# A change to a kernel

A Trainium2 kernel in raw Bass. Each change is traced through the code before it is run; then its result is given, and at the end why.

## The inputs

From the reference program:

~~~python
kernel_name = 'mk_adj_preln_d2_adj_r2_4ba3f4'
_drawn_inputs = setup_inputs
def setup_inputs(seed: int=0):
    np.random.seed(seed)
    _w = jnp.asarray
    def _rec_inputs():
        import jax
        import jax.numpy as jnp
        _gk = jax.random.key(seed)
        x = -0.0005207 + 1.001 * jax.random.normal(jax.random.fold_in(_gk, 1), (4096, 128), jnp.float32)
        _a = jax.random.bernoulli(jax.random.fold_in(_gk, 2), 0.000488281, (4096, 4096))
        adj = _a.astype(jnp.int32)
        return (x, adj)
    x, adj = _rec_inputs()
    def _L0_gnn_setup():
        import jax, jax.numpy as jnp
        import numpy as np
        N, IN_DIM, OUT_DIM = (4096, 128, 128)
        NEG_INF = -1000000000.0
        key = jax.random.key(seed)
        k1, k2, k3, k4 = jax.random.split(key, 4)
        X = jax.random.normal(k1, (N, IN_DIM), dtype=jnp.float32)
        A = jax.random.randint(k2, (N, N), 0, 2).astype(jnp.int32)
        W_fc = jax.random.normal(k3, (IN_DIM, OUT_DIM), dtype=jnp.float32) * (1.0 / np.sqrt(IN_DIM))
        b_fc = jnp.zeros((OUT_DIM,), dtype=jnp.float32)
        w_att = jax.random.normal(k4, (2 * OUT_DIM,), dtype=jnp.float32) * (1.0 / np.sqrt(2 * OUT_DIM))
        b_att = jnp.zeros((), dtype=jnp.float32)
        return {'X': X, 'A': A, 'W_fc': W_fc, 'b_fc': b_fc, 'w_att': w_att, 'b_att': b_att}
    _L0_gnn_all = _L0_gnn_setup()
    _L0_gnn_in = {k: v for k, v in _L0_gnn_all.items() if k in ('W_fc', 'b_fc', 'w_att', 'b_att')}
    del _L0_gnn_all
    def _L1_gnn_setup():
        import jax, jax.numpy as jnp
        import numpy as np
        NUM_HEADS = 4
        ALPHA = 0.2
        NEG_INF = -9000000000000000.0
        LN_EPS = 1e-05
        key = jax.random.key(seed)
        k_x, k_adj, k_W, k_a, k_g, k_b = jax.random.split(key, 6)
        N, Fin, Fout = (2048, 128, 128)
        head_dim = Fout // NUM_HEADS
        x = jax.random.normal(k_x, (N, Fin), dtype=jnp.float32)
        adj = jax.random.randint(k_adj, (N, N), 0, 2, dtype=jnp.int32)
        lim_W = 1.414 * np.sqrt(6.0 / (Fin + Fout))
        W = jax.random.uniform(k_W, (Fin, Fout), jnp.float32, -lim_W, lim_W)
        lim_a = 1.414 * np.sqrt(6.0 / (2 * head_dim + 1))
        a = jax.random.uniform(k_a, (2 * head_dim, 1), jnp.float32, -lim_a, lim_a)
        gamma = jax.random.normal(k_g, (Fout,), dtype=jnp.float32) * 0.1 + 1.0
        beta = jax.random.normal(k_b, (Fout,), dtype=jnp.float32) * 0.1
        return {'x': x, 'adj': adj, 'W': W, 'a': a, 'gamma': gamma, 'beta': beta}
    _L1_gnn_all = _L1_gnn_setup()
    _L1_gnn_in = {k: v for k, v in _L1_gnn_all.items() if k in ('W', 'a', 'gamma', 'beta')}
    del _L1_gnn_all
    return {'x': x, 'adj': adj, 'L0_gnn_W_fc': _L0_gnn_in['W_fc'], 'L0_gnn_b_fc': _L0_gnn_in['b_fc'], 'L0_gnn_w_att': _L0_gnn_in['w_att'], 'L0_gnn_b_att': _L0_gnn_in['b_att'], 'L1_gnn_W': _L1_gnn_in['W'], 'L1_gnn_a': _L1_gnn_in['a'], 'L1_gnn_gamma': _L1_gnn_in['gamma'], 'L1_gnn_beta': _L1_gnn_in['beta']}
def setup_inputs(seed=0):
    import zlib
    import numpy as np
    out = dict(_drawn_inputs(seed))
    spreads = {'L0_gnn_b_fc': (0.0, 0.1)}
    factors = {}
    for name, (base, spread) in spreads.items():
        noise = np.random.default_rng([zlib.crc32(name.encode()), seed]).standard_normal(out[name].shape)
        drawn = base * np.exp(spread * noise) if base else spread * noise
        out[name] = jnp.asarray(drawn.astype(out[name].dtype))
    for name, factor in factors.items():
        out[name] = (out[name] * factor).astype(out[name].dtype)
    return out
~~~

## The kernel

This version passes the check below. Parts that the changes do not touch are left out, as marked.

~~~python
import concourse.bass as bass
from concourse import mybir
from contextlib import ExitStack
def gnn_two_layers(nc, x, adj, w_fc, b_fc, w_att, b_att, w1, a1, gamma, beta, out):
    f32 = mybir.dt.float32
    bf16 = mybir.dt.bfloat16
    f16 = mybir.dt.float16
    f8 = mybir.dt.float8e4
    i32 = mybir.dt.int32
    u32 = mybir.dt.uint32
    u16 = mybir.dt.uint16
    i8 = mybir.dt.int8
    u8 = mybir.dt.uint8
    ALU = mybir.AluOpType
    ACT = mybir.ActivationFunctionType
    AX = mybir.AxisListType.X
    N, D = x.shape
    P = 128
    NB = N // P
    NT = NB // 2
    HEADS = 4
    DH = D // HEADS
    C0 = D + 1
    W0 = 3 * C0 + 1
    C1 = DH + 1
    W1 = 3 * C1
    E0, E1 = D + 2, D + 2 * HEADS
    HALF = N // 2
    GB = NB // 2
    EPS = 1e-5
    SLOPE = 0.2
    ONE = 56
    KEEP = -ONE / 128.0
    KEEP_HALVES, KEEP_SIGNS = -KEEP * 257 * 0xB0, -KEEP * 257 * 0xB8
    BANK = 512
# ... lines 36 to 38 left out
    x1_dram = nc.dram_tensor("x1_rows", (P, NT, 2 * D), f32, kind="Internal").ap()
    si_dram = nc.dram_tensor("si_rows", (HEADS * NB, P), f32, kind="Internal").ap()
    ctx = ExitStack()
    with ctx:
        def sb(name, shape, dt):
            return ctx.enter_context(nc.sbuf_tensor(name, shape, dt))
        def sem(name):
            return ctx.enter_context(nc.semaphore(name))
        def part(arena, at, shape, dt):
            size = mybir.dt.size(dt)
            n = size
            for k in shape:
                n *= k
            v = arena[:, at:at + n].bitcast(dt)
            if len(shape) == 2:
                v = v.rearrange("p (a b) -> p a b", b=shape[1])
            if len(shape) == 3:
                v = v.rearrange("p (a b c) -> p a b c", b=shape[1], c=shape[2])
            if len(shape) == 4:
                v = v.rearrange("p (a b c d) -> p a b c d", b=shape[1], c=shape[2], d=shape[3])
            return v
# ... lines 60 to 67 left out
        mask_words = [part(arena_a, 32768 + q * 2048, [HALF // 2], f16) for q in range(4)]
        srow = [part(arena_a, g * 8192, [HALF], f32) for g in range(2)]
        RING, FAR_RING = 5, 3
        PRODS = 4
        V0_BYTES = NB * W0 * 2
        arena_b = sb("arena_b", [P, V0_BYTES + GB * DH * 4], u8)
        v0 = part(arena_b, 0, [NB, W0], bf16)
# ... lines 75 to 81 left out
        PAIRS = NT // 2
        TAKEN_PAIRS = (2, 4, 6)
        CH = 4
        NCH = NB // CH
        GROUPS = 2 * NB + 2 * len(TAKEN_PAIRS)
        group_at = [c * 2 * CH + 2 * len([jj for jj in TAKEN_PAIRS if jj < c]) for c in range(NCH)]
        v1 = part(arena_b, 0, [GROUPS, 3, C1], bf16)
        v1_bytes = GROUPS * W1 * 2
        res_bytes = GB * 2 * C1 * 4
        res = part(arena_b, v1_bytes, [GB, 2, C1], f32)
        xb = part(arena_b, V0_BYTES, [2, 2, D], f32)
# ... lines 93 to 101 left out
        arena_d = sb("arena_d", [P, 2 * E0 * 4], u8)
        wx0 = part(arena_d, 0, [E0], f32)
        bias0 = part(arena_d, E0 * 4, [E0], f32)
        ac = part(arena_d, 0, [HEADS, 2, NB], f32)
        ident = sb("ident", [P, P], f32)
        ident_h = sb("ident_h", [P, P], f16)
        ones = sb("ones", [P, P], f32)
        wx1_hsum0 = sb("wx1_hsum0", [P, E1 + D], f32)
        wx1, hsum0 = wx1_hsum0[:, 0:E1], wx1_hsum0[:, E1:E1 + D]
        hsum1 = sb("hsum1", [P, HEADS, C1], f32)
        gam_bet = sb("gam_bet", [P, 2 * CH * C1], f32)
        gam, bet = gam_bet[:, 0:D], gam_bet[:, D:2 * D]
        agg_prod = sb("agg_prod", [P, 2 * CH * C1], f32)
        agg = agg_prod[:, 0:2 * C0].rearrange("p (k c) -> p k c", k=2)
        cent_hT = sb("cent_hT", [P, 4, D], f32)
        cent, hT = cent_hT[:, 0:2, :], cent_hT[:, 2:4, :]
        prods = [v.rearrange("p (j b c) -> p j b c", b=2, c=C1)
                 for v in (gam_bet[:, :], agg_prod[:, :], wx1_hsum0[:, 0:2 * CH * C1],
                           cent_hT[:, :, :].rearrange("p k d -> p (k d)")[:, 0:2 * CH * C1])]
        stats = sb("stats", [P, 2, 6], f32)
        mv = sb("mv", [P, NB, 2], f32)
        std = sb("std", [P, NB], f32)
# ... lines 124 to 126 left out
        lone = sb("lone", [P, NB], f32)
        fac = sb("fac", [P, NB], f32)
        wj = sb("wj", [P, NB], f32)
        small = sb("small", [P, 16], f32)
# ... lines 131 to 137 left out
        t_c = hT[:, 0, :].rearrange("p (h b) -> p h b", b=NB)
        si_flat = [part(arena_d, 4 * D, [HEADS * GB], f32),
                   agg[:, :, :].rearrange("p k c -> p (k c)")[:, 0:HEADS * GB]]
        siT = [part(arena_d, 0, [P], f32)[0:HEADS * GB, :], hT[0:HEADS * GB, 1, :]]
        ps = ctx.enter_context(nc.psum_tensor("ps", [P, 8 * BANK], f32))
        ps_words = [ps[:, k * BANK:(k + 1) * BANK].bitcast(f16) for k in range(2)]
        ps_codes = [ps[:, k * BANK:(k + 1) * BANK].bitcast(u16) for k in range(2)]
# ... lines 145 to 156 left out
        X_LOADS = 4
# ... lines 158 to 213 left out
        exps_made = sem("exps_made")
        siT_made = sem("siT_made")
# ... lines 216 to 222 left out
        rest_used = sem("rest_used")
        bank_done = sem("bank_done")
        bank_read = sem("bank_read")
        v1_made = sem("v1_made")
        v1_prod = sem("v1_prod")
        v1_hi = sem("v1_hi")
        v1_rest = sem("v1_rest")
        v1_mid = sem("v1_mid")
        v1_taken = sem("v1_taken")
        fin_steps = sem("fin_steps")
        head_out = sem("head_out")
        o_stats = sem("o_stats")
        o_aggr = sem("o_aggr")
# ... lines 236 to 246 left out
        NU = NT
        BANKS = 8
        EPI = 7
        DVE_Q = (1, 2, 3)
        DVE_PAIRS = (2, 3, 4, 5, 6, 7)
        DVE_CMPS = len(DVE_PAIRS)
        FIN_STEPS = 7
        FARS = NU - len(TAKEN_PAIRS)
        OG = 4
        NOG = NB // OG
        VECTOR_GROUPS, POOL_GROUPS, SHARED_GROUPS = (NOG // 2, NOG // 2 + 1), (NOG - 1,), (NOG - 2,)
# ... lines 258 to 266 left out
        def flat(ap):
            return ap.rearrange("p a c -> p (a c)")
# ... lines 269 to 271 left out
        def wait_value(eng, signal, value):
            eng.wait_ge(signal, value).then_inc(waits_passed, 1)
        def mean_variance(dve, raw, done, first, count, steps):
# ... lines 275 to 280 left out
            dve.wait_ge(done, steps + 3)
            nc.vector.tensor_scalar(mean, total, 0.5, None, ALU.mult).then_inc(done, 1)
            nc.vector.tensor_tensor(gap2, gap, gap, ALU.mult).then_inc(done, 1)
            nc.vector.tensor_scalar(var, var, 1.0 / D, None, ALU.mult).then_inc(done, 1)
            dve.wait_ge(done, steps + 6)
            nc.vector.scalar_tensor_tensor(out=var, in0=gap2, scalar=0.25, in1=var,
                                           op0=ALU.mult, op1=ALU.add).then_inc(done, 1)
        V1_STARTS = {c - 4: (0, c) for c in range(5, NCH)}
        for h in range(1, HEADS):
            for c in range(NCH):
                V1_STARTS[(2 * h - 1) * PAIRS + 3 + c] = (h, c)
        def taken(u):
            return u % 2 == 1 and u % NU // 2 in TAKEN_PAIRS
        far_order = [u for u in range(HEADS * 2 * NU) if not taken(u)]
        far_place = {u: n for n, u in enumerate(far_order)}
        def fars_until(u):
            return len([v for v in far_order if v <= u])
        def far_slot(u):
            return far_place[u] % FAR_RING
        def v1_chunk(h, c):
            js = slice(c * CH, (c + 1) * CH)
            prod4 = prods[(h * NCH + c) % PRODS]
            dst = v1[:, group_at[c]:group_at[c] + 2 * CH]
            return prod4, prod4.rearrange("p j b c -> p (j b) c"), dst, js
        def v1_product(dve, h, c):
            prod4, _, _, js = v1_chunk(h, c)
            m = h * NCH + c
            if m >= PRODS:
                dve.wait_ge(v1_made, m - PRODS + 1)
            elif m == PRODS - 1:
                dve.wait_ge(exps_made, 4)
            bd_h = bd[:, h, js, :]
            nc.vector.tensor_copy(prod4[:, :, :, DH], bd_h)
            rows = hx[:, js, h * DH:(h + 1) * DH]
            nc.vector.tensor_tensor(prod4[:, :, :, 0:DH], rows.unsqueeze(2).to_broadcast([P, CH, 2, DH]),
                                    bd_h.unsqueeze(3).to_broadcast([P, CH, 2, DH]), ALU.mult)\
                .then_inc(v1_prod, 1)
        def v1_first_rest(dve, h, c):
            _, prod, dst, _ = v1_chunk(h, c)
            dve.wait_ge(v1_hi, h * NCH + c + 1)
            nc.vector.tensor_tensor(prod, prod, dst[:, :, 0, :], ALU.subtract).then_inc(v1_rest, 1)
        def v1_low(dve, h, c):
            _, prod, dst, _ = v1_chunk(h, c)
            dve.wait_ge(v1_mid, h * NCH + c + 1)
            nc.vector.tensor_tensor(dst[:, :, 2, :], prod, dst[:, :, 1, :], ALU.subtract).then_inc(v1_made, 1)
            if c in TAKEN_PAIRS:
                dve.wait_ge(v1_made, h * NCH + c + 1)
                at = group_at[c]
                nc.vector.tensor_scalar(v1[:, at + 2 * CH:at + 2 * CH + 2], v1[:, at + 5:at + 9:2],
                                        -1.0, None, ALU.mult).then_inc(v1_taken, 1)
        def v1_high(act, h, c):
            _, prod, dst, _ = v1_chunk(h, c)
            act.wait_ge(v1_prod, h * NCH + c + 1)
            if h > 0:
                act.wait_ge(rest_used, (h - 1) * (2 * NU) + NU + (c + 1) * (CH // 2) + 2)
            nc.scalar.activation(dst[:, :, 0, :], prod, ACT.Copy).then_inc(v1_hi, 1)
        def v1_middle(act, h, c):
            _, prod, dst, _ = v1_chunk(h, c)
            act.wait_ge(v1_rest, h * NCH + c + 1)
            nc.scalar.activation(dst[:, :, 1, :], prod, ACT.Copy).then_inc(v1_mid, 1)
        def o_rows(n):
            return hx[:, n * OG:(n + 1) * OG, 0:D]
        def o_x1_rows(n):
            return o_x1_half[n // (NOG // 2)][:, n % (NOG // 2) * OG:(n % (NOG // 2) + 1) * OG, :]
        block = ctx.enter_context(nc.Block())
        @block.sync
        def _(sp):
# ... lines 348 to 382 left out
            def rows(h, g):
                sp.dma_start(srow[g], si_v[h, g].partition_broadcast(P)).then_inc(srow_in[g], 16)
# ... lines 385 to 395 left out
            with sp.Fori(1, HEADS) as h:
                for g in range(2):
                    wait_value(sp, cmp_act, h * (2 * NU) + (g + 1 - 2) * NU)
                    wait_value(sp, cmp_dve, h * (2 * DVE_CMPS) + (g + 1 - 2) * DVE_CMPS)
                    rows(h, g)
            sp.wait_ge(v1_made, HEADS * NCH)
            for to, vector in ((gam, gamma), (bet, beta)):
                sp.dma_start(to, vector.partition_broadcast(P)).then_inc(gb_in, 16)
            for u in range(2):
                sp.wait_ge(x1_stored[u], 16 * (NT // 2))
            for g in range(2):
                sp.wait_ge(cmp_act, (2 * HEADS - 1 + g) * NU)
                sp.wait_ge(cmp_dve, (2 * HEADS - 1 + g) * DVE_CMPS)
                sp.dma_start(o_x1_half[g].rearrange("p (t q) d -> p t (q d)", q=2),
# ... lines 410 to 426 left out
        def _(pool):
# ... lines 428 to 436 left out
            def add_to_colsum(B, k):
                nc.gpsimd.tensor_tensor(colsum[:, :], colsum[:, :], row(hx, B, slice(0, D)), ALU.add)\
                    .then_inc(colsum_steps, 1)
                wait_value(pool, colsum_steps, k)
# ... lines 441 to 454 left out
            nc.gpsimd.memset(colsum[:, :], 0.0).then_inc(colsum_steps, 1)
            pool.wait_ge(colsum_steps, NB + 2)
            def sums(s):
                wait_value(pool, h1_made, s * 2 + 2)
                for k in range(2):
                    add_to_colsum(s * 2 + k, s * 2 + (k + NB + 3))
            with pool.Fori(0, NT) as s:
                sums(s)
            pool.wait_ge(gb_in, 32)
            for n in range(NOG):
                if n % (NOG // 2) == 0:
                    pool.wait_ge(o_x1[n // (NOG // 2)], 16)
                nc.gpsimd.tensor_tensor(o_x1_rows(n), o_x1_rows(n),
                                        bet[:, :].unsqueeze(1).to_broadcast([P, OG, D]), ALU.add)\
                    .then_inc(o_xbeta, 1)
            pool.wait_ge(o_xbeta, NOG)
            for k, n in enumerate((*range(NOG // 2), *POOL_GROUPS)):
                pool.wait_ge(o_norm, k + 1)
# ... lines 473 to 477 left out
        def _(act):
# ... lines 479 to 570 left out
            def compare_unit(h, g, jj, k):
                u = h * (2 * NU) + g * NU + jj * 2 + k
                act.wait_ge(q_made, 2)
                if u >= RING:
                    act.wait_ge(q_used, u - RING + 3)
                    if not taken(u - RING):
                        act.wait_ge(rest_made, fars_until(u - RING) + 2)
                both = k == 0 or jj not in DVE_PAIRS
                for p in range(2 if both else 1):
                    last = nc.scalar.activation(
                        near_i8[u % RING][:, :, p], srow[g], ACT.Sign, scale=-1.0,
                        bias=nsj[:, h, jj * 4 + 2 * k + p:jj * 4 + 2 * k + p + 1])
                last.then_inc(cmp_act, 1)
# ... lines 584 to 587 left out
            for k, slope in enumerate((1.0, SLOPE)):
                nc.scalar.activation(bd[:, :, :, k], t_a, ACT.Exp, scale=slope).then_inc(exps_made, 1)
            copy_si(1)
            act.wait_ge(si_out[0], 16)
            act.wait_ge(aexp_in, 2)
            for k, t_k in enumerate((t_b, t_c)):
                nc.scalar.activation(ac[:, :, k, :], t_k, ACT.Exp).then_inc(exps_made, 1)
            for c in range(1, 4):
                v1_high(act, 0, c)
            compare_unit(0, 0, 0, 1)
            for c in range(1, 4):
                v1_middle(act, 0, c)
            v1_high(act, 0, 4)
            v1_middle(act, 0, 4)
            for h in range(HEADS):
                for g in range(2):
                    if h + g > 0:
                        act.wait_ge(srow_in[g], h * 16 + 16)
                    for jj in range(PAIRS):
                        at = (2 * h + g) * PAIRS + jj
                        if at > 0:
                            compare_unit(h, g, jj, 0)
                        if at - 4 in V1_STARTS:
                            v1_middle(act, *V1_STARTS[at - 4])
                        if at - 2 in V1_STARTS:
                            v1_high(act, *V1_STARTS[at - 2])
                        if at > 0:
                            compare_unit(h, g, jj, 1)
            for g in range(2):
                blk = slice(g * GB, (g + 1) * GB)
                act.wait_ge(o_aggr, 7 * (g + 1))
                nc.scalar.activation(std[:, blk], mv[:, blk, 1], ACT.Sqrt, bias=eps[:, :]).then_inc(o_std, 1)
# ... lines 620 to 626 left out
        def _(dve):
# ... lines 628 to 841 left out
            def compare_last(h, g, jj):
                u = h * (2 * NU) + g * NU + jj * 2 + 1
                if u >= RING:
                    dve.wait_ge(q_used, u - RING + 3)
                    if not taken(u - RING):
                        dve.wait_ge(rest_made, fars_until(u - RING) + 2)
                nc.vector.tensor_scalar(near_i8[u % RING][:, :, 1], srow[g], nsj[:, h, jj * 4 + 3:jj * 4 + 4],
                                        float(ONE), ALU.is_gt, ALU.mult).then_inc(cmp_dve, 1)
            def keep_near(h, g, jj, k):
                u = h * (2 * NU) + g * NU + jj * 2 + k
                dve.wait_ge(cmp_act, u + 1)
                if k == 1 and jj in DVE_PAIRS:
                    dve.wait_ge(cmp_dve, (2 * h + g) * DVE_CMPS + DVE_PAIRS.index(jj) + 1)
                nc.vector.tensor_tensor(near_u32[u % RING], near_u32[u % RING], adjacency(g, jj, k),
                                        ALU.bitwise_and).then_inc(q_made, 1)
            def keep_far(h, g, jj, k):
                u = h * (2 * NU) + g * NU + jj * 2 + k
                if taken(u):
                    return
                dve.wait_ge(q_made, u + 3)
                if far_place[u] >= FAR_RING:
                    dve.wait_ge(rest_used, far_order[far_place[u] - FAR_RING] + 3)
                nc.vector.tensor_tensor(far_u32[far_slot(u)], near_u32[u % RING], adjacency(g, jj, k), ALU.bitwise_xor)\
                    .then_inc(rest_made, 1)
            def sums(h, g):
                if h + g > 0:
                    dve.wait_ge(head_out, h * 2 + g)
                for n in range(BANKS):
                    if n < BANKS - 1:
                        dve.wait_ge(bank_done, h * (2 * BANKS - 2) + g * (BANKS - 1) + n + 1)
                    else:
                        dve.wait_ge(rest_used, h * (2 * NU) + (g + 1) * NU + 2)
                    nc.vector.tensor_reduce(
                        res[:, 2 * n:2 * n + 2].rearrange("p a b c -> p (a b) c"),
                        ps_acc[:, n, 0:4 * W1].rearrange("p (a s c) -> p a c s", s=3, c=C1), AX, ALU.add)\
                        .then_inc(bank_read, 1)
            near, far = res[:, :, 0, :], res[:, :, 1, :]
            head_den, head_rden = wsum[:, 0:GB], wsum[:, GB:NB]
            def fin_done(w, n):
                dve.wait_ge(fin_steps, w * FIN_STEPS + n)
            def fin_near(h, g):
                dve.wait_ge(bank_read, (2 * h + g + 2) * BANKS)
                dve.wait_ge(exps_made, 4)
                nc.vector.tensor_tensor(near, near, ac[:, h, 0, g * GB:(g + 1) * GB].unsqueeze(2)
                                        .to_broadcast([P, GB, C1]), ALU.mult).then_inc(fin_steps, 1)
            def fin_far(h, g):
                nc.vector.tensor_tensor(far, far, ac[:, h, 1, g * GB:(g + 1) * GB].unsqueeze(2)
                                        .to_broadcast([P, GB, C1]), ALU.mult).then_inc(fin_steps, 1)
            def fin_both(h, g):
                fin_done(2 * h + g, 2)
                nc.vector.tensor_tensor(near, near, far, ALU.add).then_inc(fin_steps, 1)
            def fin_den(h, g):
                fin_done(2 * h + g, 3)
                nc.vector.scalar_tensor_tensor(out=head_den, in0=lone[:, g * GB:(g + 1) * GB], scalar=float(N),
                                               in1=near[:, :, DH], op0=ALU.mult, op1=ALU.add)\
                    .then_inc(fin_steps, 1)
            def fin_lone(h, g):
                nc.vector.tensor_tensor(far[:, :, 0:DH], lone[:, g * GB:(g + 1) * GB].unsqueeze(2)
                                        .to_broadcast([P, GB, DH]),
                                        hsum1[:, h:h + 1, 0:DH].to_broadcast([P, GB, DH]), ALU.mult)\
                    .then_inc(fin_steps, 1)
            def fin_reciprocal(h, g):
                fin_done(2 * h + g, 5)
                nc.vector.reciprocal(head_rden, head_den).then_inc(fin_steps, 1)
            def fin_add_lone(h, g):
                nc.vector.tensor_tensor(near[:, :, 0:DH], near[:, :, 0:DH], far[:, :, 0:DH], ALU.add)\
                    .then_inc(fin_steps, 1)
            def fin_rows(h, g):
                fin_done(2 * h + g, 7)
                dve.wait_ge(v1_prod, (h + 1) * NCH)
                nc.vector.tensor_tensor(hx[:, g * GB:(g + 1) * GB, h * DH:(h + 1) * DH], near[:, :, 0:DH],
                                        head_rden.unsqueeze(2).to_broadcast([P, GB, DH]), ALU.mult)\
                    .then_inc(head_out, 1)
            def first_chunk():
                dve.wait_ge(exps_made, 2)
                v1_product(dve, 0, 0)
                _, prod, dst, _ = v1_chunk(0, 0)
                dve.wait_ge(v1_prod, 1)
                nc.vector.tensor_copy(dst[:, :, 0, :], prod).then_inc(v1_hi, 1)
                v1_first_rest(dve, 0, 0)
                dve.wait_ge(v1_rest, 1)
                nc.vector.tensor_copy(dst[:, :, 1, :], prod).then_inc(v1_mid, 1)
                v1_low(dve, 0, 0)
                for c in range(1, 5):
                    v1_product(dve, 0, c)
            def pair(h, g, jj):
                at = (2 * h + g) * PAIRS + jj
                before = ((h, 0) if g else (h - 1, 1)) if h + g > 0 else None
                if jj == 0:
                    dve.wait_ge(srow_in[g], h * 16 + 16)
                if jj in DVE_PAIRS:
                    compare_last(h, g, jj)
                keep_near(h, g, jj, 0)
                if before and jj == 1:
                    fin_near(*before)
                if before and jj == 2:
                    fin_both(*before)
                if before and jj == 3:
                    fin_add_lone(*before)
                if at == 0:
                    first_chunk()
                keep_near(h, g, jj, 1)
                if at == 0:
                    dve.wait_ge(x1_stored[1], 16 * (NT // 2))
                if before and jj == 0:
                    sums(*before)
                if at == 0:
                    for c in range(1, 4):
                        v1_first_rest(dve, 0, c)
                if at - 2 in V1_STARTS:
                    v1_first_rest(dve, *V1_STARTS[at - 2])
                keep_far(h, g, jj, 0)
                if before and jj == 1:
                    fin_far(*before)
                if before and jj == 2:
                    fin_den(*before)
                    fin_lone(*before)
                if at == 0:
                    for c in range(1, 4):
                        v1_low(dve, 0, c)
                    v1_first_rest(dve, 0, 4)
                if at == 1:
                    v1_low(dve, 0, 4)
                if at - 4 in V1_STARTS:
                    v1_low(dve, *V1_STARTS[at - 4])
                if at in V1_STARTS:
                    v1_product(dve, *V1_STARTS[at])
                keep_far(h, g, jj, 1)
                if before and jj == 2:
                    fin_reciprocal(*before)
                if before and jj == 3:
                    fin_rows(*before)
            def statistics(g):
                for n in range(GB):
                    last = nc.vector.bn_stats(o_raw[:, n, :], hx[:, g * GB + n, 0:D])
                last.then_inc(o_stats, 1)
                dve.wait_ge(o_stats, g + 1)
                mean_variance(dve, o_raw, o_aggr, g * GB, GB, 7 * g)
            def scales(g):
                blk = slice(g * GB, (g + 1) * GB)
                dve.wait_ge(o_std, g + 1)
                nc.vector.reciprocal(rstd[:, blk], std[:, blk]).then_inc(o_rstd, 1)
                dve.wait_ge(o_rstd, g + 1)
                nc.vector.scalar_tensor_tensor(out=o_bias[:, blk], in0=mv[:, blk, 0], scalar=-1.0,
                                               in1=rstd[:, blk], op0=ALU.mult, op1=ALU.mult)\
                    .then_inc(o_bias_made, 1)
            H = HEADS - 1
            for h in range(HEADS):
                for g in range(2):
                    for jj in range(PAIRS):
                        pair(h, g, jj)
                        if (h, g, jj) == (H, 1, 4):
                            dve.wait_ge(head_out, 2 * HEADS - 1)
                            statistics(0)
                        if (h, g, jj) == (H, 1, 6):
                            scales(0)
            sums(H, 1)
            fin_near(H, 1)
            fin_far(H, 1)
            fin_both(H, 1)
            fin_den(H, 1)
            fin_lone(H, 1)
            fin_reciprocal(H, 1)
            fin_add_lone(H, 1)
            fin_rows(H, 1)
            dve.wait_ge(head_out, 2 * HEADS)
            statistics(1)
            scales(1)
# ... lines 1010 to 1031 left out
        def _(pe):
# ... lines 1033 to 1140 left out
            pe.wait_ge(siT_made, 1)
            def multiply(h, g, jj, far, k, p, n):
                apart = k == 1 and jj in TAKEN_PAIRS
                group = group_at[jj] + 4 * k + 2 * p
                bank = n // 2
                at = (n % 2) * 2 * W1
                first = bool(jj == 0 and not far and k == 0 and p == 0 and n % 2 == 0)
                final = bool(jj == PAIRS - 1 and far and k == 1 and p == 1 and n % 2 == 1)
                if apart and far:
                    stationary = adj_f8[:, 2 * jj + 1, g * HALF + n * P:g * HALF + (n + 1) * P, p]
                else:
                    u = (2 * h + g) * NU + 2 * jj + k
                    stationary = (far_f8[far_slot(u)] if far else near_f8[u % RING])[:, n * P:(n + 1) * P, p]
                if apart and not far:
                    step = 4 - p
                    moving = v1[:, group:group + 2 * step].rearrange("q (a e) s c -> q a e (s c)", e=step)[:, :, 0]
                    to = ps_acc[:, bank, at:at + 2 * W1].rearrange("q (a c) -> q a c", a=2)
                else:
                    moving = v1[:, group + far].rearrange("q s c -> q (s c)")
                    to = ps_acc[:, bank, at + far * W1:at + far * W1 + W1]
                return nc.tensor.matmul(to, stationary, moving, start=first, stop=final, skip_group_check=True)
            for h in range(HEADS):
                for g in range(2):
                    for jj in range(PAIRS):
                        u = h * (2 * NU) + g * NU + 2 * jj
                        if g == 0:
                            pe.wait_ge(v1_made, h * NCH + jj + 1)
                            if jj in TAKEN_PAIRS:
                                pe.wait_ge(v1_taken, h * len(TAKEN_PAIRS) + TAKEN_PAIRS.index(jj) + 1)
                        if jj == 0:
                            pe.wait_ge(q_made, u + 4)
# ... lines 1172 to 1211 left out
_INS = ['x', 'adj', 'L0_gnn_W_fc', 'L0_gnn_b_fc', 'L0_gnn_w_att', 'L0_gnn_b_att',
        'L1_gnn_W', 'L1_gnn_a', 'L1_gnn_gamma', 'L1_gnn_beta']
_OUTS = [((4096, 128), 'float32')]
def kernel(**inputs):
# ... lines 1216 to 1221 left out
    for name in _INS:
# ... lines 1223 to 1226 left out
        args.append(nc.dram_tensor(f"in_{name}_dram", a.shape, _mybir.dt.from_np(a.dtype), kind="ExternalInput").ap())
    for i, (shape, dtype) in enumerate(_OUTS):
        dt = _mybir.dt.from_np(_np.dtype(dtype))
        args.append(nc.dram_tensor(f"out_{i}_dram", shape, dt, kind="ExternalOutput").ap())
# ... lines 1231 to 1235 left out
~~~

## The check

Each version is built for the chip and then run in the instruction-level simulator with its race detector on. The run must end, and the outputs must be finite and agree with the reference within bounds. A version can fail by a data race, a semaphore race, a deadlock, NaN or inf, wrong values, a read of memory that it has not written, or a refusal by the build. The simulator fills memory that was never written with NaN and refuses most reads of bytes that still belong to an earlier tile. The race detector takes semaphore waits and drains, with what follows from them, as order. Queue order serves between TensorE's matmuls and transposes, except in the row-tile case below; on another engine it does not order a compute instruction's write after an earlier compute instruction's read, whatever the distance. It also counts as data races, when nothing orders them, two engines on one PSUM bank and 32-partition quadrant, reads included; two matmuls from different row tiles of one tiling mode into one bank and quadrant; and two Pool instructions in which different Q7 cores both read or both write the same 16 partitions, the cores being counted from each operand's start partition. A wait on an engine's compute instruction covers its earlier compute instructions. Most reads of SBUF or PSUM bytes last written under another tensor's name are refused, padding included.

## Change 1, to the kernel above

~~~diff
--- before.py
+++ after.py
@@ -68,7 +68,6 @@
         mask_words = [part(arena_a, 32768 + q * 2048, [HALF // 2], f16) for q in range(4)]
         srow = [part(arena_a, g * 8192, [HALF], f32) for g in range(2)]
         RING, FAR_RING = 5, 3
-        PRODS = 4
         V0_BYTES = NB * W0 * 2
         arena_b = sb("arena_b", [P, V0_BYTES + GB * DH * 4], u8)
         v0 = part(arena_b, 0, [NB, W0], bf16)
@@ -83,9 +82,14 @@
         TAKEN_PAIRS = (2, 4, 6)
         CH = 4
         NCH = NB // CH
+        QB = 8
+        NQ = NB // QB
         GROUPS = 2 * NB + 2 * len(TAKEN_PAIRS)
-        group_at = [c * 2 * CH + 2 * len([jj for jj in TAKEN_PAIRS if jj < c]) for c in range(NCH)]
+        quarter_at = [q * 2 * QB + 2 * len([jj for jj in TAKEN_PAIRS if jj // 2 < q]) for q in range(NQ)]
+        taken_at = {jj: quarter_at[jj // 2] + 2 * QB + 2 * len([i for i in TAKEN_PAIRS if i // 2 == jj // 2 and i < jj])
+                    for jj in TAKEN_PAIRS}
         v1 = part(arena_b, 0, [GROUPS, 3, C1], bf16)
+        v1_reach = part(arena_b, 0, [GROUPS + 2 * QB, 3, C1], bf16)
         v1_bytes = GROUPS * W1 * 2
         res_bytes = GB * 2 * C1 * 4
         res = part(arena_b, v1_bytes, [GB, 2, C1], f32)
@@ -103,21 +107,19 @@
         wx0 = part(arena_d, 0, [E0], f32)
         bias0 = part(arena_d, E0 * 4, [E0], f32)
         ac = part(arena_d, 0, [HEADS, 2, NB], f32)
-        ident = sb("ident", [P, P], f32)
+        spare = sb("spare", [P, 2 * P + E1 + D], f32)
+        ident, ones = spare[:, 0:P], spare[:, P:2 * P]
+        wx1, hsum0 = spare[:, 2 * P:2 * P + E1], spare[:, 2 * P + E1:2 * P + E1 + D]
+        lone_rows = spare[:, 0:GB * DH].rearrange("p (n c) -> p n c", c=DH)
         ident_h = sb("ident_h", [P, P], f16)
-        ones = sb("ones", [P, P], f32)
-        wx1_hsum0 = sb("wx1_hsum0", [P, E1 + D], f32)
-        wx1, hsum0 = wx1_hsum0[:, 0:E1], wx1_hsum0[:, E1:E1 + D]
         hsum1 = sb("hsum1", [P, HEADS, C1], f32)
-        gam_bet = sb("gam_bet", [P, 2 * CH * C1], f32)
-        gam, bet = gam_bet[:, 0:D], gam_bet[:, D:2 * D]
-        agg_prod = sb("agg_prod", [P, 2 * CH * C1], f32)
-        agg = agg_prod[:, 0:2 * C0].rearrange("p (k c) -> p k c", k=2)
-        cent_hT = sb("cent_hT", [P, 4, D], f32)
-        cent, hT = cent_hT[:, 0:2, :], cent_hT[:, 2:4, :]
-        prods = [v.rearrange("p (j b c) -> p j b c", b=2, c=C1)
-                 for v in (gam_bet[:, :], agg_prod[:, :], wx1_hsum0[:, 0:2 * CH * C1],
-                           cent_hT[:, :, :].rearrange("p k d -> p (k d)")[:, 0:2 * CH * C1])]
+        late = sb("late", [P, 2 * QB * C1], f32)
+        gam, bet = late[:, 0:D], late[:, D:2 * D]
+        agg = late[:, 2 * D:2 * D + 2 * C0].rearrange("p (k c) -> p k c", k=2)
+        cent_hT = sb("cent_hT", [P, 2 * QB * C1], f32)
+        cent = cent_hT[:, 0:2 * D].rearrange("p (k d) -> p k d", k=2)
+        hT = cent_hT[:, 2 * D:4 * D].rearrange("p (k d) -> p k d", k=2)
+        prods = [v.rearrange("p (j b c) -> p j b c", b=2, c=C1) for v in (late[:, :], cent_hT[:, :])]
         stats = sb("stats", [P, 2, 6], f32)
         mv = sb("mv", [P, NB, 2], f32)
         std = sb("std", [P, NB], f32)
@@ -229,6 +231,8 @@
         v1_rest = sem("v1_rest")
         v1_mid = sem("v1_mid")
         v1_taken = sem("v1_taken")
+        v1_half = sem("v1_half")
+        lone_made = sem("lone_made")
         fin_steps = sem("fin_steps")
         head_out = sem("head_out")
         o_stats = sem("o_stats")
@@ -250,7 +254,7 @@
         DVE_Q = (1, 2, 3)
         DVE_PAIRS = (2, 3, 4, 5, 6, 7)
         DVE_CMPS = len(DVE_PAIRS)
-        FIN_STEPS = 7
+        FIN_STEPS = 5
         FARS = NU - len(TAKEN_PAIRS)
         OG = 4
         NOG = NB // OG
@@ -285,10 +289,15 @@
             dve.wait_ge(done, steps + 6)
             nc.vector.scalar_tensor_tensor(out=var, in0=gap2, scalar=0.25, in1=var,
                                            op0=ALU.mult, op1=ALU.add).then_inc(done, 1)
-        V1_STARTS = {c - 4: (0, c) for c in range(5, NCH)}
+        V1_PRODUCTS = {0: (0, 2), 2: (0, 3)}
+        V1_HIGHS = {2: (0, 2), 4: (0, 3)}
+        V1_MIDDLES = {3: (0, 2), 5: (0, 3)}
+        V1_LOWS = {3: (0, 2), 5: (0, 3)}
         for h in range(1, HEADS):
-            for c in range(NCH):
-                V1_STARTS[(2 * h - 1) * PAIRS + 3 + c] = (h, c)
+            at = (2 * h - 1) * PAIRS
+            V1_HIGHS.update({at + 4: (h, 0), at + 6: (h, 1), at + 9: (h, 2), at + 10: (h, 3)})
+            V1_MIDDLES.update({at + 6: (h, 0), at + 7: (h, 1), at + 11: (h, 2), at + 12: (h, 3)})
+            V1_LOWS.update({at + 6: (h, 0), at + 8: (h, 1), at + 11: (h, 2), at + 12: (h, 3)})
         def taken(u):
             return u % 2 == 1 and u % NU // 2 in TAKEN_PAIRS
         far_order = [u for u in range(HEADS * 2 * NU) if not taken(u)]
@@ -297,46 +306,47 @@
             return len([v for v in far_order if v <= u])
         def far_slot(u):
             return far_place[u] % FAR_RING
-        def v1_chunk(h, c):
-            js = slice(c * CH, (c + 1) * CH)
-            prod4 = prods[(h * NCH + c) % PRODS]
-            dst = v1[:, group_at[c]:group_at[c] + 2 * CH]
-            return prod4, prod4.rearrange("p j b c -> p (j b) c"), dst, js
-        def v1_product(dve, h, c):
-            prod4, _, _, js = v1_chunk(h, c)
-            m = h * NCH + c
-            if m >= PRODS:
-                dve.wait_ge(v1_made, m - PRODS + 1)
-            elif m == PRODS - 1:
-                dve.wait_ge(exps_made, 4)
+        def v1_quarter(q, js=slice(0, QB)):
+            prod4 = prods[q % 2][:, js]
+            dst = v1[:, quarter_at[q] + 2 * js.start:quarter_at[q] + 2 * js.stop]
+            return prod4, prod4.rearrange("p j b c -> p (j b) c"), dst
+        def v1_product(eng, waiter, h, q):
+            prod4, _, _ = v1_quarter(q)
+            js = slice(q * QB, (q + 1) * QB)
+            if h * NQ + q >= 2:
+                waiter.wait_ge(v1_made, h * NQ + q - 1)
+            waiter.wait_ge(exps_made, 4 if q else 2)
             bd_h = bd[:, h, js, :]
-            nc.vector.tensor_copy(prod4[:, :, :, DH], bd_h)
+            eng.tensor_copy(prod4[:, :, :, DH], bd_h)
             rows = hx[:, js, h * DH:(h + 1) * DH]
-            nc.vector.tensor_tensor(prod4[:, :, :, 0:DH], rows.unsqueeze(2).to_broadcast([P, CH, 2, DH]),
-                                    bd_h.unsqueeze(3).to_broadcast([P, CH, 2, DH]), ALU.mult)\
+            eng.tensor_tensor(prod4[:, :, :, 0:DH], rows.unsqueeze(2).to_broadcast([P, QB, 2, DH]),
+                              bd_h.unsqueeze(3).to_broadcast([P, QB, 2, DH]), ALU.mult)\
                 .then_inc(v1_prod, 1)
-        def v1_first_rest(dve, h, c):
-            _, prod, dst, _ = v1_chunk(h, c)
-            dve.wait_ge(v1_hi, h * NCH + c + 1)
+        def v1_first_rest(dve, h, q):
+            _, prod, dst = v1_quarter(q)
+            dve.wait_ge(v1_hi, h * NQ + q + 1)
             nc.vector.tensor_tensor(prod, prod, dst[:, :, 0, :], ALU.subtract).then_inc(v1_rest, 1)
-        def v1_low(dve, h, c):
-            _, prod, dst, _ = v1_chunk(h, c)
-            dve.wait_ge(v1_mid, h * NCH + c + 1)
+        def v1_low(dve, h, q):
+            _, prod, dst = v1_quarter(q)
+            dve.wait_ge(v1_mid, h * NQ + q + 1)
             nc.vector.tensor_tensor(dst[:, :, 2, :], prod, dst[:, :, 1, :], ALU.subtract).then_inc(v1_made, 1)
-            if c in TAKEN_PAIRS:
-                dve.wait_ge(v1_made, h * NCH + c + 1)
-                at = group_at[c]
-                nc.vector.tensor_scalar(v1[:, at + 2 * CH:at + 2 * CH + 2], v1[:, at + 5:at + 9:2],
-                                        -1.0, None, ALU.mult).then_inc(v1_taken, 1)
-        def v1_high(act, h, c):
-            _, prod, dst, _ = v1_chunk(h, c)
-            act.wait_ge(v1_prod, h * NCH + c + 1)
+            v1_negate(dve, h, q)
+        def v1_negate(dve, h, q):
+            for jj in TAKEN_PAIRS:
+                if jj // 2 == q:
+                    dve.wait_ge(v1_made, h * NQ + q + 1)
+                    at = quarter_at[q] + 8 * (jj % 2) + 5
+                    nc.vector.tensor_scalar(v1[:, taken_at[jj]:taken_at[jj] + 2], v1[:, at:at + 4:2],
+                                            -1.0, None, ALU.mult).then_inc(v1_taken, 1)
+        def v1_high(act, h, q):
+            _, prod, dst = v1_quarter(q)
+            act.wait_ge(v1_prod, h * NQ + q + 1)
             if h > 0:
-                act.wait_ge(rest_used, (h - 1) * (2 * NU) + NU + (c + 1) * (CH // 2) + 2)
+                act.wait_ge(rest_used, (h - 1) * (2 * NU) + NU + (q + 1) * (QB // 2) + 2)
             nc.scalar.activation(dst[:, :, 0, :], prod, ACT.Copy).then_inc(v1_hi, 1)
-        def v1_middle(act, h, c):
-            _, prod, dst, _ = v1_chunk(h, c)
-            act.wait_ge(v1_rest, h * NCH + c + 1)
+        def v1_middle(act, h, q):
+            _, prod, dst = v1_quarter(q)
+            act.wait_ge(v1_rest, h * NQ + q + 1)
             nc.scalar.activation(dst[:, :, 1, :], prod, ACT.Copy).then_inc(v1_mid, 1)
         def o_rows(n):
             return hx[:, n * OG:(n + 1) * OG, 0:D]
@@ -398,7 +408,8 @@
                     wait_value(sp, cmp_act, h * (2 * NU) + (g + 1 - 2) * NU)
                     wait_value(sp, cmp_dve, h * (2 * DVE_CMPS) + (g + 1 - 2) * DVE_CMPS)
                     rows(h, g)
-            sp.wait_ge(v1_made, HEADS * NCH)
+            sp.wait_ge(v1_taken, HEADS * len(TAKEN_PAIRS))
+            sp.wait_ge(v1_made, HEADS * NQ)
             for to, vector in ((gam, gamma), (bet, beta)):
                 sp.dma_start(to, vector.partition_broadcast(P)).then_inc(gb_in, 16)
             for u in range(2):
@@ -460,6 +471,27 @@
                     add_to_colsum(s * 2 + k, s * 2 + (k + NB + 3))
             with pool.Fori(0, NT) as s:
                 sums(s)
+            def summing(h, g):
+                pool.wait_ge(bank_read, (2 * h + g + 1) * BANKS + 1)
+            def rows_for_lone(h, g):
+                if h + g > 0:
+                    pool.wait_ge(head_out, 2 * h + g)
+                nc.gpsimd.tensor_tensor(lone_rows, lone[:, g * GB:(g + 1) * GB].unsqueeze(2).to_broadcast([P, GB, DH]),
+                                        hsum1[:, h:h + 1, 0:DH].to_broadcast([P, GB, DH]), ALU.mult)\
+                    .then_inc(lone_made, 1)
+            for h in range(HEADS):
+                for g in range(2):
+                    if (h, g) == (HEADS - 1, 1):
+                        break
+                    summing(h, g)
+                    if g == 0 and h < HEADS - 1:
+                        v1_product(nc.gpsimd, pool, h + 1, 0)
+                        v1_product(nc.gpsimd, pool, h + 1, 1)
+                    if g == 1:
+                        v1_product(nc.gpsimd, pool, h + 1, 2)
+                        v1_product(nc.gpsimd, pool, h + 1, 3)
+                    rows_for_lone(h, g)
+            rows_for_lone(HEADS - 1, 1)
             pool.wait_ge(gb_in, 32)
             for n in range(NOG):
                 if n % (NOG // 2) == 0:
@@ -592,13 +624,9 @@
             act.wait_ge(aexp_in, 2)
             for k, t_k in enumerate((t_b, t_c)):
                 nc.scalar.activation(ac[:, :, k, :], t_k, ACT.Exp).then_inc(exps_made, 1)
-            for c in range(1, 4):
-                v1_high(act, 0, c)
             compare_unit(0, 0, 0, 1)
-            for c in range(1, 4):
-                v1_middle(act, 0, c)
-            v1_high(act, 0, 4)
-            v1_middle(act, 0, 4)
+            v1_high(act, 0, 1)
+            v1_middle(act, 0, 1)
             for h in range(HEADS):
                 for g in range(2):
                     if h + g > 0:
@@ -607,12 +635,15 @@
                         at = (2 * h + g) * PAIRS + jj
                         if at > 0:
                             compare_unit(h, g, jj, 0)
-                        if at - 4 in V1_STARTS:
-                            v1_middle(act, *V1_STARTS[at - 4])
-                        if at - 2 in V1_STARTS:
-                            v1_high(act, *V1_STARTS[at - 2])
+                        late_middle = jj == PAIRS - 1
+                        if at in V1_MIDDLES and not late_middle:
+                            v1_middle(act, *V1_MIDDLES[at])
+                        if at in V1_HIGHS:
+                            v1_high(act, *V1_HIGHS[at])
                         if at > 0:
                             compare_unit(h, g, jj, 1)
+                        if at in V1_MIDDLES and late_middle:
+                            v1_middle(act, *V1_MIDDLES[at])
             for g in range(2):
                 blk = slice(g * GB, (g + 1) * GB)
                 act.wait_ge(o_aggr, 7 * (g + 1))
@@ -879,51 +910,53 @@
             head_den, head_rden = wsum[:, 0:GB], wsum[:, GB:NB]
             def fin_done(w, n):
                 dve.wait_ge(fin_steps, w * FIN_STEPS + n)
-            def fin_near(h, g):
+            def fin_factors(h, g):
                 dve.wait_ge(bank_read, (2 * h + g + 2) * BANKS)
                 dve.wait_ge(exps_made, 4)
-                nc.vector.tensor_tensor(near, near, ac[:, h, 0, g * GB:(g + 1) * GB].unsqueeze(2)
-                                        .to_broadcast([P, GB, C1]), ALU.mult).then_inc(fin_steps, 1)
-            def fin_far(h, g):
-                nc.vector.tensor_tensor(far, far, ac[:, h, 1, g * GB:(g + 1) * GB].unsqueeze(2)
-                                        .to_broadcast([P, GB, C1]), ALU.mult).then_inc(fin_steps, 1)
+                factors = ac[:, h, :, g * GB:(g + 1) * GB].rearrange("p k n -> p n k")
+                nc.vector.tensor_tensor(res, res, factors.unsqueeze(3).to_broadcast([P, GB, 2, C1]), ALU.mult)\
+                    .then_inc(fin_steps, 1)
             def fin_both(h, g):
-                fin_done(2 * h + g, 2)
+                fin_done(2 * h + g, 1)
                 nc.vector.tensor_tensor(near, near, far, ALU.add).then_inc(fin_steps, 1)
             def fin_den(h, g):
-                fin_done(2 * h + g, 3)
+                fin_done(2 * h + g, 2)
                 nc.vector.scalar_tensor_tensor(out=head_den, in0=lone[:, g * GB:(g + 1) * GB], scalar=float(N),
                                                in1=near[:, :, DH], op0=ALU.mult, op1=ALU.add)\
                     .then_inc(fin_steps, 1)
-            def fin_lone(h, g):
-                nc.vector.tensor_tensor(far[:, :, 0:DH], lone[:, g * GB:(g + 1) * GB].unsqueeze(2)
-                                        .to_broadcast([P, GB, DH]),
-                                        hsum1[:, h:h + 1, 0:DH].to_broadcast([P, GB, DH]), ALU.mult)\
-                    .then_inc(fin_steps, 1)
             def fin_reciprocal(h, g):
-                fin_done(2 * h + g, 5)
+                fin_done(2 * h + g, 3)
                 nc.vector.reciprocal(head_rden, head_den).then_inc(fin_steps, 1)
             def fin_add_lone(h, g):
-                nc.vector.tensor_tensor(near[:, :, 0:DH], near[:, :, 0:DH], far[:, :, 0:DH], ALU.add)\
+                dve.wait_ge(lone_made, 2 * h + g + 1)
+                nc.vector.tensor_tensor(near[:, :, 0:DH], near[:, :, 0:DH], lone_rows, ALU.add)\
                     .then_inc(fin_steps, 1)
             def fin_rows(h, g):
-                fin_done(2 * h + g, 7)
-                dve.wait_ge(v1_prod, (h + 1) * NCH)
+                fin_done(2 * h + g, 5)
+                dve.wait_ge(v1_prod, (h + 1) * NQ)
                 nc.vector.tensor_tensor(hx[:, g * GB:(g + 1) * GB, h * DH:(h + 1) * DH], near[:, :, 0:DH],
                                         head_rden.unsqueeze(2).to_broadcast([P, GB, DH]), ALU.mult)\
                     .then_inc(head_out, 1)
-            def first_chunk():
-                dve.wait_ge(exps_made, 2)
-                v1_product(dve, 0, 0)
-                _, prod, dst, _ = v1_chunk(0, 0)
+            def half_quarter(n):
+                _, prod, dst = v1_quarter(0, slice(n * 4, n * 4 + 4))
+                nc.vector.tensor_copy(dst[:, :, 0, :], prod).then_inc(v1_half, 1)
+                dve.wait_ge(v1_half, 4 * n + 1)
+                nc.vector.tensor_tensor(prod, prod, dst[:, :, 0, :], ALU.subtract).then_inc(v1_half, 1)
+                dve.wait_ge(v1_half, 4 * n + 2)
+                nc.vector.tensor_copy(dst[:, :, 1, :], prod).then_inc(v1_half, 1)
+                dve.wait_ge(v1_half, 4 * n + 3)
+                nc.vector.tensor_tensor(dst[:, :, 2, :], prod, dst[:, :, 1, :], ALU.subtract)\
+                    .then_inc(v1_half if n == 0 else v1_made, 1)
+            def first_quarter():
+                v1_product(nc.vector, dve, 0, 0)
                 dve.wait_ge(v1_prod, 1)
-                nc.vector.tensor_copy(dst[:, :, 0, :], prod).then_inc(v1_hi, 1)
-                v1_first_rest(dve, 0, 0)
-                dve.wait_ge(v1_rest, 1)
-                nc.vector.tensor_copy(dst[:, :, 1, :], prod).then_inc(v1_mid, 1)
-                v1_low(dve, 0, 0)
-                for c in range(1, 5):
-                    v1_product(dve, 0, c)
+                half_quarter(0)
+            def second_half():
+                half_quarter(1)
+                nc.vector.memset(small[:, 14:15], 0.0).then_inc(v1_hi, 1)
+                nc.vector.memset(small[:, 15:16], 0.0).then_inc(v1_rest, 1)
+                nc.vector.memset(small[:, 13:14], 0.0).then_inc(v1_mid, 1)
+                v1_negate(dve, 0, 0)
             def pair(h, g, jj):
                 at = (2 * h + g) * PAIRS + jj
                 before = ((h, 0) if g else (h - 1, 1)) if h + g > 0 else None
@@ -933,42 +966,37 @@
                     compare_last(h, g, jj)
                 keep_near(h, g, jj, 0)
                 if before and jj == 1:
-                    fin_near(*before)
+                    fin_factors(*before)
                 if before and jj == 2:
-                    fin_both(*before)
+                    fin_den(*before)
                 if before and jj == 3:
                     fin_add_lone(*before)
                 if at == 0:
-                    first_chunk()
+                    first_quarter()
                 keep_near(h, g, jj, 1)
                 if at == 0:
                     dve.wait_ge(x1_stored[1], 16 * (NT // 2))
+                    second_half()
+                    v1_product(nc.vector, dve, 0, 1)
+                if at in V1_HIGHS:
+                    v1_first_rest(dve, *V1_HIGHS[at])
                 if before and jj == 0:
+                    if at in V1_LOWS:
+                        v1_low(dve, *V1_LOWS[at])
                     sums(*before)
-                if at == 0:
-                    for c in range(1, 4):
-                        v1_first_rest(dve, 0, c)
-                if at - 2 in V1_STARTS:
-                    v1_first_rest(dve, *V1_STARTS[at - 2])
                 keep_far(h, g, jj, 0)
                 if before and jj == 1:
-                    fin_far(*before)
-                if before and jj == 2:
-                    fin_den(*before)
-                    fin_lone(*before)
-                if at == 0:
-                    for c in range(1, 4):
-                        v1_low(dve, 0, c)
-                    v1_first_rest(dve, 0, 4)
-                if at == 1:
-                    v1_low(dve, 0, 4)
-                if at - 4 in V1_STARTS:
-                    v1_low(dve, *V1_STARTS[at - 4])
-                if at in V1_STARTS:
-                    v1_product(dve, *V1_STARTS[at])
-                keep_far(h, g, jj, 1)
+                    fin_both(*before)
                 if before and jj == 2:
                     fin_reciprocal(*before)
+                if at == 0:
+                    v1_first_rest(dve, 0, 1)
+                    v1_low(dve, 0, 1)
+                if at in V1_LOWS and jj > 0:
+                    v1_low(dve, *V1_LOWS[at])
+                if at in V1_PRODUCTS:
+                    v1_product(nc.vector, dve, *V1_PRODUCTS[at])
+                keep_far(h, g, jj, 1)
                 if before and jj == 3:
                     fin_rows(*before)
             def statistics(g):
@@ -996,11 +1024,9 @@
                         if (h, g, jj) == (H, 1, 6):
                             scales(0)
             sums(H, 1)
-            fin_near(H, 1)
-            fin_far(H, 1)
+            fin_factors(H, 1)
             fin_both(H, 1)
             fin_den(H, 1)
-            fin_lone(H, 1)
             fin_reciprocal(H, 1)
             fin_add_lone(H, 1)
             fin_rows(H, 1)
@@ -1141,7 +1167,7 @@
             pe.wait_ge(siT_made, 1)
             def multiply(h, g, jj, far, k, p, n):
                 apart = k == 1 and jj in TAKEN_PAIRS
-                group = group_at[jj] + 4 * k + 2 * p
+                group = quarter_at[jj // 2] + 8 * (jj % 2) + 4 * k + 2 * p
                 bank = n // 2
                 at = (n % 2) * 2 * W1
                 first = bool(jj == 0 and not far and k == 0 and p == 0 and n % 2 == 0)
@@ -1152,8 +1178,8 @@
                     u = (2 * h + g) * NU + 2 * jj + k
                     stationary = (far_f8[far_slot(u)] if far else near_f8[u % RING])[:, n * P:(n + 1) * P, p]
                 if apart and not far:
-                    step = 4 - p
-                    moving = v1[:, group:group + 2 * step].rearrange("q (a e) s c -> q a e (s c)", e=step)[:, :, 0]
+                    step = taken_at[jj] + p - group
+                    moving = v1_reach[:, group:group + 2 * step].rearrange("q (a e) s c -> q a e (s c)", e=step)[:, :, 0]
                     to = ps_acc[:, bank, at:at + 2 * W1].rearrange("q (a c) -> q a c", a=2)
                 else:
                     moving = v1[:, group + far].rearrange("q s c -> q (s c)")
@@ -1164,7 +1190,10 @@
                     for jj in range(PAIRS):
                         u = h * (2 * NU) + g * NU + 2 * jj
                         if g == 0:
-                            pe.wait_ge(v1_made, h * NCH + jj + 1)
+                            if (h, jj) == (0, 0):
+                                pe.wait_ge(v1_half, 4)
+                            else:
+                                pe.wait_ge(v1_made, h * NQ + jj // 2 + 1)
                             if jj in TAKEN_PAIRS:
                                 pe.wait_ge(v1_taken, h * len(TAKEN_PAIRS) + TAKEN_PAIRS.index(jj) + 1)
                         if jj == 0:
~~~

### Trace

1. The diff, in order.
- `PRODS` goes. `QB = 8`, `NQ = 4`, `quarter_at`, `taken_at` and `v1_reach` arrive.
- `spare` merges ident, ones, wx1 and hsum0, and `lone_rows` lies on it.
- `late` holds gam, bet and agg. `cent_hT` grows to 528 floats. `prods` is now whole `late` and whole `cent_hT`.
- Semaphores `v1_half` and `lone_made` are new; `FIN_STEPS` becomes 5.
- Schedule tables replace `V1_STARTS`. The v1 helpers work on quarters.
- SP waits on v1_taken and v1_made before the gam/bet load.
- Pool gains products for heads 1 to 3 and `rows_for_lone`.
- ACT and DVE loops are reordered, the finish is shortened, and PE takes new groups and waits.

2. Sizes and indices. `late` is 2*8*33 = 528 floats; agg ends at 256+258 = 514. `spare` is 256+136+128 = 520, and `lone_rows` needs 512. `quarter_at` = 0, 16, 34, 52; `taken_at` = {2: 32, 4: 50, 6: 68}; GROUPS = 70. For jj=2, p=0: group 20, step 12, so the second row is 32; for p=1: group 22, step 11, row 33. For jj=6 the slice ends at 56+24 = 80, inside the 86 groups of `v1_reach` (17028 bytes, inside the 26880-byte arena_b). The negation reads 21 and 23, the far rows. The indices agree.

3. First quarter. `half_quarter(0)` raises v1_half to 4, and `half_quarter(1)` waits for 5, 6 and 7, each already raised by its predecessor; its last step makes v1_made 1. PE at (0,0) waits v1_half 4, at jj=1 v1_made 1. The three memsets bring v1_hi, v1_rest and v1_mid to 1; ACT's next increments follow `v1_prod` 2, which comes later in DVE order, so no wait is met by the wrong increment. They write `small[:, 13:16]`; the other users of `small` are in lines left out.

4. Does the schedule deadlock? Head 1 has base 8. Pool's products 0 and 1 start at bank_read 9, raised by DVE at 8. ACT's high (1,0) at 12 needs rest_used 22, units through 19, that is pair 9. Low (1,0) is at 14 and low (1,1) at 16 before `sums`. PE at pair 18 needs v1_made 6, already given. Product (1,2) needs v1_made 5 (pair 14), and (1,3) needs 6, which pair 16 gives before bank_read 17. Lows at 19 and 20 precede PE's pairs 20 and 22. No cycle appears.

5. Are Pool's new operands legal? All lie in SBUF from partition 0, so every core keeps its own 16 partitions. `rows_for_lone` waits head_out 2h+g, so the earlier `fin_add_lone` has read; lone_made 2h+g+1 gates the next read. Overwriting ident, ones, wx1 and hsum0 comes after bank_read 9, which rests on DVE and on PE's layer 1 matmuls. Nothing printed reads those names later.

6. Finish: factors 1, both 2, den 3, reciprocal 4, add 5. The waits are 1, 2, 3 and 5, matching FIN_STEPS. `fin_factors` covers both halves of `res` with a 4-D pattern. SP's load into `late` waits v1_made 16, past the last reader of the products in either buffer.

7. What shares `late`? `si_flat[1]` is the first 64 floats of agg, now 256..320 of prods[0]. It is overwritten by `v1_product(nc.vector, dve, 0, 0)` behind exps_made 2. Before the change, agg lay in `agg_prod`, prods[1], written in `first_chunk` behind the same exps_made 2 at the same place in DVE's queue. The same bytes thus keep the same order; the PE read itself lies in turn_si, left out.

8. What shares `cent_hT`? hT occupies floats 256..512. `t_c` is hT[:, 0], 256..384, and `siT[1]` is `hT[0:HEADS * GB, 1, :]`, 384..512 on partitions 0-63. Formerly this product buffer stopped at 2*CH*C1 = 264, so it touched eight floats of t_c and none of siT[1]. Now prods[1] covers 0..528. The first writer is `v1_product(nc.vector, dve, 0, 1)` at pair 0, and it writes all of siT[1].

9. Who reads siT[1]? `copy_si(1)` fills it on ACT, and its content goes to `si_dram` by a DMA that signals si_out; ACT's printed `act.wait_ge(si_out[0], 16)` guards the twin, siT[0], before `ac` is laid over it. What guards siT[1]? The product waits `exps_made` 4. ACT issues those exps after copy_si(1), si_out[0] and aexp_in 2, so the copy's write is ordered but not the DMA's read: no printed wait on si_out[1] exists.

10. Can another wait carry it? DVE has also passed srow_in[0], cmp_act 2 and x1_stored[1]. Unit (0,0,0,0) is skipped in ACT's printed loop, and only (0,0,0,1) is issued explicitly after copy_si(1), so unit 0 and its srow_in[0] wait belong to left-out lines before copy_si(1). The row load therefore cannot have waited for si_out[1]. x1_stored[1] counts x1 stores, a different DMA; the Trainium skill's DMA page states that completion is not FIFO per issuing engine. srow_in[1], which would need the stored half 1, is waited only at pair 8. The bodies of copy_si and of SP's store are left out, so a hidden link through aexp_in cannot be excluded.

11. Weighing. Indices, counts and schedule close. The exposed place is the DVE write of floats 384..512 of `cent_hT` on partitions 0-63 against the DMA read of siT[1], newly overlapping and ordered by no printed wait. The forecast is a data race there, with the doubt resting on left-out lines.

Verdict before the run: it fails with a data race (chance of passing: 40 in 100).

### Result

The version failed with a data race.

~~~text
RaceCondition: Single-core race (core 0)
WRITE(cent_hT) without proper synchronization with prior op READ(cent_hT) that updates si_out1 to 16, but this WRITE only waited on si_out1 >= 0. The prior op is SDMA packets on HWDGE queue of SP (qSPDynamicHW) engines 0,1,2,3,4,5,6,7,8,9,10,11,12,13,14,15 (#102 on engine 0).
Prior Instruction I-221 :  SP DMACopy wait:S[siT_made]>=2 out=[dt.float32@si_rows_set+8192:[[128, 64], [1, 128]]] in=[dt.float32@cent_hT_set+384:[[528, 64], [1, 128]]] queue=qSPDynamicHW mode=Copy oob_is_err=True cce_op=AluOpType.bypass single_packet=False ant_dge_precooked=False  update:S[si_out1]+=16
Current Instruction I-2535 : DVE TensorCopy wait:S[exps_made]>=4 out=[dt.float32@cent_hT_set+32:[[528, 128], [33, 16]]] in=[dt.float32@bd_set+16:[[256, 128], [1, 16]]] 
~~~

## Trying a fix

Steps 8 to 10 found this fault. The store I-221 reads `siT[1]`, floats 384 to 511 of `cent_hT` on 64 partitions, and signals si_out1. The DVE copy I-2535 in `v1_product(nc.vector, dve, 0, 1)` has only `exps_made` 4. It must also wait for si_out1 at 16.

~~~diff
--- before.py
+++ after.py
@@ -978,4 +978,5 @@
                     dve.wait_ge(x1_stored[1], 16 * (NT // 2))
                     second_half()
+                    dve.wait_ge(si_out[1], 16)
                     v1_product(nc.vector, dve, 0, 1)
                 if at in V1_HIGHS:
~~~

The wait puts both DVE writes of the first product in `cent_hT` after the whole store has read `siT[1]`; later writers follow it through `v1_made`. The store needs `siT_made` 2, which ACT gives before `exps_made` 4, so a cycle is unlikely. The remaining risk is a second fault hidden by the first: left-out users of `small[:, 13:16]`, or of the names merged into `spare`. A pass is likelier than not. Chance of passing: 77 in 100.

The patched version passed the check.

The run confirms that the added order on `si_out[1]` closes the reported race and shows no second fault; the patched version was not run on a chip. The patch cures the fault and keeps the whole change; this product, and what follows it in DVE's queue, can no longer overlap the store. The same wait on ACT, beside `act.wait_ge(si_out[0], 16)`, would also order the product, through `exps_made` 4; it was not run, and that it closes no cycle rests on left-out lines. The forecast's "which ACT gives before `exps_made` 4" guesses at left-out lines. Its "later writers follow it through `v1_made`" is true of the later products only: `v1_first_rest(dve, 0, 1)`, which rewrites the same buffer, follows through `v1_prod` and `v1_hi`.

## Why change 1 failed

The rule comes from the check's order and the Trainium skill's DMA page: a DMA's full completion count shows that it is done, and here no wait for it, by the writer itself or through another engine, reached the write. Before the change no wait was needed here, since the product buffer on `cent_hT` ended at float 264, short of `siT[1]`.

A chip could be harmed: a late DMA read would store products as `si_dram` scores. Not run.

The trace in hindsight. Steps 8 to 10 decided it and hold. The recounted group positions, the 17028 and 26880 bytes, the `v1_half` waits 5 to 7, the `v1_made` and `bank_read` counts and the finish steps agree with the code. Step 9's "`copy_si(1)` fills it" and step 10's placing of unit 0 and its row wait rested on left-out lines. The message settles the doubt about `aexp_in`: no transitive wait on `si_out1` reached the write. Step 7's "at the same place in DVE's queue" is false: the old write to `agg_prod` was the product of chunk 1, after all the work on chunk 0, while the new one is the product of quarter 0. Both stand behind `exps_made` 2, with no further wait on another engine's work between the two places. Step 7's read of `agg` in turn_si stays unseen; the patched version keeps that layout, and the memsets of `small[:, 13:16]` too, and passes.

To carry over. When a scratch buffer laid over older views is enlarged, list every view that the added bytes now cover and find, for each earlier access of one, what orders it before the first new write. For a DMA's read, look for a wait for that DMA's full count, made by the writer itself or by an engine whose later signal the writer waits for; a wait on the semaphore of a twin half stored earlier, as `si_out[0]` is here, does not serve alone.
